# A change to a kernel

A Trainium2 kernel in raw Bass. Each change is traced through the code before it is run; then its result is given, and at the end why.

## The inputs

The reference program's inputs, by name, type and shape:

~~~text
L0_attn_hidden_states: float32 [1, 2048, 512]
L0_attn_w_in: float32 [1284, 512]
L0_attn_conv_w: float32 [768, 4]
L0_attn_conv_b: float32 [768]
L0_attn_A_log: float32 [4]
L0_attn_D: float32 [4]
L0_attn_dt_bias: float32 [4]
L0_attn_w_out: float32 [512, 512]
L0_attn_ln1_w: float32 [512]
L0_attn_ln2_w: float32 [512]
L0_attn_gate_w: float32 [1792, 512]
L0_attn_up_w: float32 [1792, 512]
L0_attn_down_w: float32 [512, 1792]
L0_ffn_qweight: int32 [512, 512]
L0_ffn_scales: float32 [512, 8]
L0_ffn_zeros: float32 [512, 8]
L0_ffn_lora_A: float32 [16, 512]
L0_ffn_lora_B: float32 [512, 16]
L0_ffn_bias: float32 [512]
~~~

## The kernel

This version passes the check below. Parts that the changes do not touch are left out, as marked.

~~~python
import itertools
from contextlib import ExitStack
import concourse.bass as bass
from concourse import mybir
ALU = mybir.AluOpType
ACT = mybir.ActivationFunctionType
F32 = mybir.dt.float32
F16 = mybir.dt.float16
BF16 = mybir.dt.bfloat16
I32 = mybir.dt.int32
AX_X = mybir.AxisListType.X
P = 128
# ... lines 13 to 23 left out
def build(nc, x_in, w_in_t, conv_w, conv_b, a_log, d_skip, dt_bias, w_out_t, ln1_w, ln2_w,
          gate_t, up_t, down_t, q_t, scales_t, zeros_t, lora_a, lora_b_t, bias, out):
    T, DM = x_in.shape
    KB = DM // P
# ... lines 28 to 34 left out
    INTER = gate_t.shape[1]
    RANK = lora_a.shape[0]
    ST = 512
    NS = T // ST
    CH = ST // P
    NCH = T // P
    PAIR = 2 * P
    NP = INTER // PAIR
    NC = 4
    assert ZB == H == KB == 4 and CB == 2 + H and NTAP == 4 and INTER % PAIR == 0
    LORA_SCALE = 1.0 / RANK
    ctx = ExitStack()
    with ctx:
        def sb(name, shape, dt=F32):
            return ctx.enter_context(nc.sbuf_tensor(name, shape, dt))
        def sem(name):
            return ctx.enter_context(nc.semaphore(name))
# ... lines 52 to 54 left out
        raw_gu = sb("raw_gu", [P, 2, KB, PAIR])
# ... lines 56 to 78 left out
        n1 = sb("n1", [P, DM])
# ... lines 80 to 103 left out
        s34 = stage[:, 4096:5120].rearrange("p (s k n) -> p s k n", s=2, k=2)
        s_tmp += [s34[:, n, :, :] for n in range(2)]
        def strassen_home(g, u, s_):
            return (g.rearrange("p (a k n) -> p a k n", a=2, k=KB), u.rearrange("p (a k n) -> p a k n", a=2, k=2),
                    s_.rearrange("p (a s k n) -> p a s k n", a=2, s=4, k=2))
        w_st = [strassen_home(n1[:, :].bitcast(F16), d_diag[:, :, :].rearrange("p h q -> p (h q)").bitcast(F16)[:, 0:512],
# ... lines 110 to 124 left out
        dw = raw_gu[:, :, :, :].rearrange("p g k n -> p (g k n)")[:, 0:NPC * NTAP * P].rearrange("p (b t q) -> p b t q", b=NPC, t=NTAP)
# ... lines 126 to 128 left out
        cT_all = raw_gu[:, :, :, :].rearrange("p g k n -> p (g k n)").bitcast(F16)
# ... lines 130 to 149 left out
        mx = sb("mx", [P, 2])
# ... lines 151 to 161 left out
        mxa3 = sb("mxa3", [P, 3])
        pw3 = sb("pw3", [P, 3])
# ... lines 164 to 168 left out
        sw3 = sb("sw3", [P, 3])
# ... lines 170 to 190 left out
        PS = ctx.enter_context(nc.psum_tensor("PS", [P, 8, 512], F32))
        B_P = (0, 1, 2)
        B_TA, B_TB, B_G, B_CS, B_YT, B_SS = range(2, 8)
        W_IN_PIECES = (slice(DI, DI + 2 * P), slice(DI + 2 * P, NPROJ), slice(0, DI))
        W_BANKS = ((4, 5), (6, 7))
        B_MAX = 6
        MAX_AT = (0, 2 * P)
        SLOTS = ((0, 1, 2), (3, 4), (5, 6, 7), (8, 9))
# ... lines 199 to 208 left out
        def bank(b):
            return PS[:, b, :]
        def heads(b):
            return PS[:, b, :].rearrange("p (h q) -> p h q", h=H)
# ... lines 213 to 225 left out
        e_max = sem("e_max"); e_maxT = sem("e_maxT"); e_max1 = sem("e_max1"); e_all = sem("e_all"); e_wsum = sem("e_wsum"); e_scale = sem("e_scale"); e_whi = sem("e_whi"); e_wlo = sem("e_wlo"); e_small = sem("e_small"); e_fhi = sem("e_fhi"); e_flo = sem("e_flo")
# ... lines 227 to 244 left out
        e_h2T, e_ncs, e_gu, e_tanh_g, e_silu_g, e_gated, e_gated_hi = (
            sem(n) for n in "e_h2T e_ncs e_gu e_tanh_g e_silu_g e_gated e_gated_hi".split())
        e_T, e_thi, e_tlo, e_norm, e_sadd, e_add, e_dn, e_ev, e_p1, = (
            sem(n) for n in "e_T e_thi e_tlo e_norm e_sadd e_add e_dn e_ev e_p1 ".split())
        e_gated_lo, e_down, e_acc, e_w_gu0, e_w_gu1d, e_w_hi, e_fold, e_mk = (
            sem(n) for n in "e_gated_lo e_down e_acc e_w_gu0 e_w_gu1d e_w_hi e_fold e_mk".split())
        e_scx, e_wscale, e_dsx, e_descale, e_c_var, e_c_rstd, e_c_scale = (
# ... lines 252 to 257 stand in the diff
        def put(key, done, b=None):
            b = next(turn) if b is None else b
            PLAN[key] = b, freed[b]
            freed[b] = done
        def put_proj(i, q):
            put(("proj", i, q), (e_conv, i * CB + q + 1) if q < CB else (e_sz, i * ZB + q - CB + 1))
        for q in range(NPL):
            put_proj(0, q)
            if q in (3, 5):
                c = NF + (q - 3) // 2
                put(("f", c), (e_x1, c + 1))
        for c in range(NCH):
            i, j = divmod(c, CH)
# ... lines 271 to 277 stand in the diff
                put(("gu", j, 0), (e_gated, j + 1), B_P[0])
                put(("gu", j, 1), (e_gated, j + 1), B_P[1])
            put(("w", c), (e_x2, c + 1), None if i + 1 < NS else B_P[2])
            if i + 1 < NS:
                for q in SLOTS[j][1:]:
                    put_proj(i + 1, q)
        PLAN["mx", 1] = B_SS, (e_state, NCH)
        def gu_bank(p, n, g):
            return PLAN["gu", n, g][0] if p == 0 and n < EARLY_GU else 2 * (n % 2) + g
        NU = (NP - 1) * 4
        UNITS = [(p, x, u) for p in range(1, NP)
# ... lines 289 to 292 left out
        DOWNS = [(0, c) for c in range(2 * CH, NCH)] + [(p, c) for p in range(1, NP - 1) for c in range(NCH)]
# ... lines 294 to 309 left out
        def downs_of(m):
            n = (4, 2, 1, 1)[m] if m < 4 else 4
            first = (0, 4, 6, 7)[m] if m < 4 else 8 + 4 * (m - 4)
            return list(range(first, first + n))
# ... lines 314 to 338 left out
        def _(sp_):
# ... lines 340 to 367 left out
            def load_pair(p):
                cols = bass.ds(p * PAIR, PAIR)
                if p > 1:
                    sp_.wait_ge(e_w_gu1d, p * 2 - 1)
                sp_.dma_start(raw_gu[:, 0, :, :], gate_v[:, :, cols]).then_inc(s_raw, 16)
                sp_.dma_start(raw_gu[:, 1, :, :], up_v[:, :, cols]).then_inc(s_raw, 16)
                if p > 1:
                    sp_.wait_ge(e_w_gu1d, p * 2)
                sp_.dma_start(raw_d[:, :, :], down_t[cols, :].rearrange("(b p) n -> p b n", p=P)).then_inc(s_raw, 16)
# ... lines 377 to 409 left out
            for c in range(NCH):
# ... lines 411 to 413 left out
                if c == 3 * CH + 1:
                    sp_.wait_ge(e_w_gu1d, 2)
# ... lines 416 to 422 left out
            for p in range(2, NP):
# ... lines 424 to 439 left out
        def _(po):
            n_self = [0]
            def chain(ins):
                n_self[0] += 1
                ins.then_inc(e_pool, 1)
# ... lines 445 to 464 left out
            def scan_c(c, j):
                cols = slice(j * P, (j + 1) * P)
# ... lines 467 to 469 left out
                po.tensor_tensor(xbc[s][:, 2:CB, cols], xbc[s][:, 2:CB, cols], ecs[:, j % 2, :, :], ALU.mult).then_inc(e_Cdec, 1)
# ... lines 471 to 565 left out
            def t_op(q, n):
# ... lines 567 to 580 left out
                elif n == 2:
                    po.tensor_tensor(t1, t3, t1, ALU.subtract).then_inc(e_T, 1)
# ... lines 583 to 585 left out
                elif n == 4:
                    po.wait_ge(e_T, 4 * q + 1)
                    po.tensor_tensor(t3, t2_, t3, ALU.subtract).then_inc(e_T, 1)
                elif n == 5:
                    po.wait_ge(e_T, 4 * q + 2)
                    po.tensor_tensor(t2_, t2_, t1, ALU.subtract).then_inc(e_T, 1)
# ... lines 592 to 594 left out
                else:
                    po.wait_ge(e_T, 4 * q + 3)
                    po.tensor_tensor(t4, t2_, t4, ALU.subtract).then_inc(e_T, 1)
            def s_adds(p):
                base = (p - 1) * 4
                a11, a12, a21, a22 = (raw_gu[:, g, k:k + 2, :] for g in range(2) for k in (0, 2))
# ... lines 601 to 605 left out
                po.tensor_tensor(s_tmp[2], a11, a21, ALU.subtract).then_inc(e_sadd, 1)
                po.wait_ge(e_sadd, base + 1)
                po.tensor_tensor(s_tmp[1], s_tmp[0], a11, ALU.subtract).then_inc(e_sadd, 1)
                po.wait_ge(e_sadd, base + 3)
                po.tensor_tensor(s_tmp[3], a12, s_tmp[1], ALU.subtract).then_inc(e_sadd, 1)
# ... lines 611 to 627 left out
            def unit(m):
# ... lines 629 to 632 left out
                if p + 1 < NP and n == 2:
# ... lines 634 to 658 left out
        def _(ac):
            def hi0(c, j):
                ac.wait_ge(e_x_scale, c + 1)
                if 0 < c <= NF:
                    ac.wait_ge(e_n0_tr, c)
                if c == NF:
                    ac.wait_ge(s_h1[1], 16)
                elif c > NF:
                    ac.wait_ge(s_n0T, (c - NF) * 16)
                for dst in ((n0[:, :],) if c < NF else (n0[:, :], n0_p[:, 0, :])):
                    last = ac.activation(dst, x_t[:, j, :], ACT.Identity, scale=r0[:, c:c + 1], bias=b0[:, c:c + 1])
                last.then_inc(e_n0_hi, 1)
            def tc0(c):
# ... lines 672 to 674 left out
                ac.activation(nT32[c % 2].rearrange("p k t -> p (k t)"), bank(B_TA), ACT.Copy).then_inc(e_n0T, 1)
# ... lines 676 to 688 left out
            def hi2(c, j):
# ... lines 690 to 692 left out
                ac.activation(h2n_p[:, 0, :], x2[:, j % 2, :], ACT.Copy, scale=r2[:, c:c + 1]).then_inc(e_h2_hi, 1)
# ... lines 694 to 700 left out
            def scan1(c, j):
                s = j % 2
                ac.wait_ge(e_xB_tr, c + 1)
                if c - 1 > 0:
                    ac.wait_ge(e_dstate, c - 1)
                ac.activation(tm[:, s, :, :], PS[:, B_TB, 0:2 * P].rearrange("p (a t) -> p a t", a=2), ACT.Copy).then_inc(e_xB_T, 1)
# ... lines 707 to 722 left out
            def scan2(c, j):
                s = j % 2
                ac.wait_ge(e_wv, c + 1)
                for h in range(H):
                    last = ac.activation(xds[:, s, h, :], tm[:, s, 0, :], ACT.Copy, scale=wv[:, s, h:h + 1])
                last.then_inc(e_xds, 1)
            def hi_gu(x):
                for g in range(2):
                    last = ac.activation(w_gu[0][:, g, :, x * P:(x + 1) * P], raw_gu[:, g, :, x * P:(x + 1) * P], ACT.Copy, scale=sw3[:, g:g + 1])
                return last
            def cut_a():
                ac.wait_ge(e_wscale, 1)
                hi_gu(0).then_inc(e_w_hi, 1)
# ... lines 736 to 742 left out
            def build_dw(b):
                for k in range(NTAP):
                    last = ac.activation(dw[:, b, k, :], ident[:, :], ACT.Copy, scale=cw[:, b, k:k + 1])
                last.then_inc(e_dw, 1)
            def conv_pre(b):
# ... lines 748 to 750 left out
                ac.activation(pre[:, w, 0:NTAP - 1], hist[:, b, :], ACT.Copy)
                ac.activation(pre[:, w, NTAP - 1:], bank(PLAN["proj", 0, b][0]), ACT.Copy).then_inc(e_conv, 1)
                ac.wait_ge(e_conv, b + 1)
                ac.activation(hist[:, b, :], pre[:, w, ST:], ACT.Copy).then_inc(e_hist, 1)
# ... lines 755 to 760 left out
            def conv(i, b):
# ... lines 762 to 767 left out
                ac.activation(pre[:, w, 0:NTAP - 1], hist[:, b, :], ACT.Copy)
                ac.activation(pre[:, w, NTAP - 1:], src, ACT.Copy)
# ... lines 770 to 772 left out
                ac.activation(hist[:, b, :], pre[:, w, ST:], ACT.Copy).then_inc(e_hist, 1)
# ... lines 774 to 778 left out
            def tanh_z(i, h):
                if i * ZB + h > 0:
                    ac.wait_ge(e_sz, i * ZB + h)
                ac.wait_ge(e_proj, i * NPL + CB + h + 1)
                ac.activation(th[:, 1, :], bank(PLAN["proj", i, CB + h][0]), ACT.Tanh, scale=d_ih[:, :]).then_inc(e_tanh_z, 1)
# ... lines 784 to 786 left out
            def slot_a(i, q):
                if q < CB:
                    conv(i, q)
                else:
                    tanh_z(i, q - CB)
# ... lines 792 to 794 left out
            def w_in_hi(piece):
                for k in range(KB):
                    last = ac.activation(w_in[0][:, k, piece], raw_in[:, k, piece], ACT.Copy, scale=lsw[:, k:k + 1])
                last.then_inc(e_whi, 1)
            def fold(g):
                if g == 0:
                    ac.wait_ge(s_raw, 48)
                for k in range(KB):
                    last = ac.activation(raw_gu[:, g, k, :], raw_gu[:, g, k, :], ACT.Copy, scale=ln2[:, k:k + 1])
                last.then_inc(e_fold, 1)
            def step(c):
                i, j = divmod(c, CH)
                a = c + 2 * CH
                if c > 0:
                    i_late, late = (c - 1) // CH + 1, SLOTS[(c - 1) % CH][1:]
                if c + 1 < NCH:
                    scan_ecs(c + 1, (c + 1) % CH)
                    scan1(c + 1, (c + 1) % CH)
                if c > 0 and i_late < NS:
                    for q in late[1:]:
                        slot_a(i_late, q)
                    slot_b(i_late, late[0])
                if a + 1 < NCH:
                    hi0(a + 1, (a + 1) % CH)
                if c > 0 and i_late < NS:
                    for q in late[1:]:
                        slot_b(i_late, q)
                if c > 0:
# ... lines 823 to 828 stand in the diff
                    scan2(c + 1, (c + 1) % CH)
                if c == 3 * CH:
                    t_his(0, 0, 1, 2, 3)
                renorm(c)
# ... lines 833 to 839 stand in the diff
                else:
                    gate_a(0, j)
                    gate_b(0, j)
                square(c, j)
                if i + 1 < NS:
                    slot_a(i + 1, SLOTS[j][1])
                if c in (2 * CH - 2, 2 * CH - 1):
# ... lines 847 to 851 left out
            def prologue():
                conv_pre(0)
                hi1(4, 0)
                for k in range(KB):
                    ac.activation(w_ffn[0][:, k, :], wf[:, k, :], ACT.Copy, scale=sw[:, 0:1]).then_inc(e_fhi, 1)
                conv_pre(1)
                hi0(6, 2)
# ... lines 859 to 863 left out
                hi1(5, 1)
                conv_post(1)
                hi0(7, 3)
                conv(0, 3)
                conv_post(2)
                conv(0, 4)
                tanh(0, 3)
# ... lines 871 to 885 stand in the diff
                ac.wait_ge(s_win[k], 16)
                ac.activation(stage[:, :].bitcast(BF16)[:, k * NPROJ:(k + 1) * NPROJ], raw_in[:, k, :], ACT.Abs, accum_out=mxk[:, k:k + 1]).then_inc(e_wsum, 1)
            ac.dma_start(zt[0:NG, :], zeros_t).then_inc(s_la, 16)
            ac.wait_ge(e_szero, 1)
            ac.dma_start(sel_rows[R_LORA:R_LORA + RANK, :], lora_a).then_inc(s_la, 16)
            ac.dma_start(al[:, :], a_log.broadcast_to([P, H])).then_inc(s_head, 16)
            ac.dma_start(ln1[:, :], ln1_w).then_inc(s_head, 16)
            ac.dma_start(cw[:, :, :], conv_w.rearrange("p (b t) -> p b t", b=CB)).then_inc(s_head, 16)
            hi0(0, 0)
            tc0(0)
            hi0(1, 1)
# ... lines 897 to 901 left out
            hi0(2, 2)
# ... lines 903 to 906 left out
            hi0(3, 3)
# ... lines 908 to 912 left out
            hi0(4, 0)
# ... lines 914 to 917 left out
            hi0(5, 1)
# ... lines 919 to 922 left out
            def dn_hi(p):
                ac.activation(w_dn[p % 2][:, 0, :, :], raw_d[:, :, :], ACT.Copy, scale=sw3[:, 2:3]).then_inc(e_w_hi, 1)
# ... lines 925 to 927 left out
            def norm(p, part):
                if part == 0:
                    ac.wait_ge(e_wscale, p + 1)
                for n in ((0, 1, 2), (3, 4, 5), (6, 7))[part]:
                    src = raw_gu[:, n // KB, n % KB, :]
                    last = ac.activation(src, src, ACT.Copy, scale=lsw3[:, n:n + 1])
                if part == 2:
                    last.then_inc(e_norm, 1)
            def hi_st(p, x, part):
                cols = slice(x * P, (x + 1) * P)
# ... lines 938 to 944 stand in the diff
                    ac.activation(s_[:, 0, 0, :, :], s_tmp[0][:, :, cols], ACT.Copy)
                    return ac.activation(s_[:, 0, 1, :, :], s_tmp[1][:, :, cols], ACT.Copy)
                return ac.activation(s_[:, 0, 2:4, :, :], s34[:, :, :, cols], ACT.Copy)
            def st_a(p, part):
                if part == 0:
                    if p > 1:
                        ac.wait_ge(e_gu, 2 * NS + 7 * (last_unit(p - 1, 0) + 1))
                    else:
                        ac.wait_ge(e_wo, NCH)
                last = hi_st(p, 0, part)
                if part == 2:
                    last.then_inc(e_w_hi, 1)
            def st_b(p, part):
# ... lines 958 to 963 left out
                if part == 2:
                    last.then_inc(e_w_hi, 1)
# ... lines 966 to 968 left out
            def t_hi(q, r_):
# ... lines 970 to 975 left out
                ac.activation(t_home(q, 0, r_), t_sum(q, r_), ACT.Copy).then_inc(e_thi, 1)
# ... lines 977 to 987 left out
            def hi_s(m, ab):
# ... lines 989 to 997 left out
                ac.activation(m_of(p, x)[:, 0, i, :], (c22 if ab else u3)[m % 2], ACT.Copy).then_inc(e_gated_hi, 1)
            def copy_p1(m):
# ... lines 1000 to 1004 left out
                ac.activation(p1s, p_bank(m, IP1), ACT.Copy).then_inc(e_p1, 1)
            def evict(d):
# ... lines 1007 to 1013 left out
                ac.activation(d_tmps[d % 3], bank(d_bank(d)), ACT.Copy, scale=d_d[:, p % 3:p % 3 + 1]).then_inc(e_ev, 1)
# ... lines 1015 to 1021 left out
            def gate_b(p, n):
                k = order_of(p)[n]
                ac.wait_ge(e_gated, n + 1)
                ac.activation(m_of(p, k // NS)[:, 0, k % NS, :], gp[:, n % 2, :], ACT.Copy).then_inc(e_gated_hi, 1)
# ... lines 1026 to 1035 left out
            for part in range(3):
                st_a(1, part)
# ... lines 1038 to 1044 left out
            def weight_work(p, n, part):
                if n == 0 and p > 1:
                    st_b(p, part)
                elif p + 1 < NP:
                    if n == 2:
                        norm(p + 1, part)
                    if n == 3:
                        st_a(p + 1, part)
# ... lines 1053 to 1102 left out
        def _(ve):
            n_self = [0]
            def chain(ins):
                n_self[0] += 1
                ins.then_inc(e_dve, 1)
                ve.wait_ge(e_dve, n_self[0])
            def link(ins, s, count):
                ins.then_inc(s, 1)
                ve.wait_ge(s, count)
# ... lines 1112 to 1119 left out
            def power_of_two(pw_, sw_, top, link_):
                link_(ve.tensor_scalar(top, top, TINY, None, ALU.max))
                link_(ve.tensor_scalar(pw_.bitcast(I32), top.bitcast(I32), 0x7F800000, None, ALU.bitwise_and))
                link_(ve.tensor_scalar(sw_.bitcast(I32), pw_.bitcast(I32), 0x7F800000, None, ALU.bitwise_xor))
                link_(ve.tensor_scalar(sw_, sw_, 2.0 ** (W_TOP - 1), None, ALU.mult))
            def stats(src, mv, stat, e_link, base, e_ve):
                link(ve.bn_stats(stat, src), e_link, base + 1)
                link(ve.bn_aggr(mv[:, 0:2], stat), e_link, base + 2)
# ... lines 1128 to 1132 left out
            def prep0(c, j):
                ve.wait_ge(s_x[j], (c * 1 + (CH - j)) * (16 // CH))
                stats(x_t[:, j, :], mv0[:, c, :], st6[:, 0, :], e_x_bn, c * 2, e_x_var)
# ... lines 1136 to 1139 left out
            def ffn_weight(k):
                s_, z = W_BANKS[k % 2]
                ve.wait_ge(s_q[k], 16)
                ve.wait_ge(e_parts, k + 1)
                chain(ve.scalar_tensor_tensor(wf[:, k, :], bank(s_), LORA_SCALE, q_raw[:, k, :], ALU.mult, ALU.mult))
                ve.scalar_tensor_tensor(wf[:, k, :], bank(z), LORA_SCALE, wf[:, k, :], ALU.mult, ALU.add).then_inc(e_wf, 1)
            def ffn_max():
# ... lines 1147 to 1149 left out
                ve.tensor_reduce(mx[:, 0:1], mxf[:, :], AX_X, ALU.max).then_inc(e_max, 1)
            def max_row(n):
                ve.wait_ge(e_maxT, n + 1)
                ve.tensor_reduce(mx1[:, n:n + 1], PS[0:1, B_MAX, MAX_AT[n]:MAX_AT[n] + P], AX_X, ALU.max).then_inc(e_max1, 1)
            def max_all(n):
                ve.wait_ge(e_all, n + 1)
                chain(ve.tensor_copy(mxa[:, n:n + 1], PS[:, B_MAX, MAX_AT[n] + P:MAX_AT[n] + P + 1]))
            def ffn_scale():
                max_all(0)
                power_of_two(pw[:, 0:1], sw[:, 0:1], mxa[:, 0:1], chain)
                ve.sem_inc(e_scale, 1)
                chain(ve.tensor_scalar(d_f[:, :], pw[:, 0:1], 0.5 * 2.0 ** -W_TOP / ACT_SCALE, None, ALU.mult))
            def ffn_lo():
                for k in range(KB):
                    ve.wait_ge(e_fhi, k + 1)
                    ve.scalar_tensor_tensor(w_ffn[1][:, k, :], wf[:, k, :], sw[:, 0:1], w_ffn[0][:, k, :],
                                            ALU.mult, ALU.subtract).then_inc(e_flo, 1)
            def w_in_bound():
# ... lines 1168 to 1170 left out
                ve.tensor_reduce(mx[:, 1:2], mxk[:, :], AX_X, ALU.max, apply_absolute_value=True).then_inc(e_max, 1)
            def w_in_scale():
                max_all(1)
                power_of_two(pw[:, 1:2], sw[:, 1:2], mxa[:, 1:2], chain)
# ... lines 1175 to 1187 left out
            def w_in_lo(n):
                ve.wait_ge(e_whi, n + 1)
                piece = W_IN_PIECES[n]
                for k in range(KB):
                    last = ve.scalar_tensor_tensor(w_in[1][:, k, piece], raw_in[:, k, piece], lsw[:, k:k + 1], w_in[0][:, k, piece],
                                                   ALU.mult, ALU.subtract)
                last.then_inc(e_wlo, 1)
            def lo(pair_, src):
                return ve.tensor_tensor(pair_[:, 1, :], src, pair_[:, 0, :], ALU.subtract)
            def lo0(c, j):
                ve.wait_ge(e_n0_hi, c + 1)
                lo(n0_p, n0[:, :]).then_inc(e_n0_lo, 1)
# ... lines 1200 to 1202 left out
            def lo2(c):
                ve.wait_ge(e_h2_hi, c + 1)
                ve.scalar_tensor_tensor(h2n_p[:, 1, :], x2[:, c % 2, :], r2[:, c:c + 1], h2n_p[:, 0, :],
                                        ALU.mult, ALU.subtract).then_inc(e_h2_lo, 1)
            def x1_stats(c, j, b):
                ve.wait_ge(e_ffn, c + 1)
                ve.wait_ge(*biased(c))
                link(ve.scalar_tensor_tensor(chunk_of(xs, c), bank(b), 0.5 / ACT_SCALE if c < NF else d_f[:, :], x_t[:, j, :], ALU.mult, ALU.add),
                     e_x1, c + 1)
                stats(chunk_of(xs, c), mv1[:, c, :], st6[:, 1, :], e_x1_bn, c * 2, e_x1_var)
            def cut_decay(i, k):
                base = i * 3
                rows = PS[:, B_TB, ROW_AT:ROW_AT + P]
                if k == 0:
                    ve.wait_ge(e_cs_col, i + 1)
                    ve.tensor_copy(cs_b[0:K_CS, :], rows[0:K_CS]).then_inc(e_cs_cut, 1)
                    ve.tensor_scalar(ncs[:, i % 2, :], PS[:, B_TB, COL_AT:COL_AT + NT], -1.0, None, ALU.mult).then_inc(e_ncs, 1)
                elif k == 1:
                    ve.wait_ge(e_cs_cut, base + 1)
                    ve.tensor_tensor(cs_r[0:3 * NT, :], rows[0:3 * NT], cs_b[0:3 * NT, :], ALU.subtract).then_inc(e_cs_cut, 1)
# ... lines 1223 to 1225 left out
                else:
                    ve.wait_ge(e_cs_cut, base + 3)
                    ve.tensor_tensor(cs_b[0:NT, :], cs_r[0:NT, :], cs_b[0:NT, :], ALU.subtract).then_inc(e_cs_b, 1)
# ... lines 1229 to 1232 left out
            def scan1(c, j):
                s = j % 2
                ve.wait_ge(e_G, c + 1)
                ve.wait_ge(e_Ld, c + 1)
                if c - 1 > 0:
                    ve.wait_ge(e_Y, c - 1)
                for h in range(H):
                    last = ve.scalar_tensor_tensor(S[:, s, h, :], heads(B_G)[:, h, :], dt[:, (c // CH) % 2, j * H + h:j * H + h + 1], Ld[:, h, :],
                                                   ALU.mult, ALU.mult)
                last.then_inc(e_S, 1)
            def gate_y(c, j):
                cols = slice(j * P, (j + 1) * P)
# ... lines 1245 to 1247 left out
                y = szs[(c // CH) % 2][:, :, cols]
                ve.scalar_tensor_tensor(y, heads(B_YT), d_ih[:, :], y, ALU.mult, ALU.mult).then_inc(e_y, 1)
            def advance(c, j):
# ... lines 1251 to 1253 left out
                for h in range(H):
                    last = ve.scalar_tensor_tensor(state[:, h, :], state[:, h, :], ecs[:, s, h, P - 1:P], heads(B_SS)[:, h, :],
# ... lines 1256 to 1263 left out
            def taps(i, b, beside=None):
# ... lines 1265 to 1267 left out
                for k in range(NTAP - 1):
                    if k > 0:
                        ve.wait_ge(e_tapx, base + k)
                    ins = ve.scalar_tensor_tensor(xbc[i % 2][:, b, :], pre[:, w, k:k + ST], cw[:, b, k:k + 1], xbc[i % 2][:, b, :],
                                                  ALU.mult, ALU.add)
                    ins.then_inc(e_tapx if k < NTAP - 2 else e_taps, 1)
# ... lines 1274 to 1278 left out
            def silu_z(i, h):
                ve.wait_ge(e_tanh_z, i * ZB + (h + 1))
                ve.scalar_tensor_tensor(szs[i % 2][:, h, :], th[:, 1, :], 1.0, bank(PLAN["proj", i, CB + h][0]), ALU.add, ALU.mult).then_inc(e_sz, 1)
            def maximum_gu(g):
                ve.wait_ge(e_fold, g + 1)
                return ve.tensor_reduce(mx3[:, g:g + 1], raw_gu[:, g, :, :], mybir.AxisListType.XY, ALU.max, apply_absolute_value=True)
# ... lines 1285 to 1287 left out
            def bound_g(p, g):
                if g == 0:
                    ve.wait_ge(s_raw, (p + 1) * 48)
                ve.tensor_reduce(mk[:, g * KB:(g + 1) * KB], raw_gu[:, g, :, :], AX_X, ALU.max, apply_absolute_value=True).then_inc(e_mk, 1)
            def bounds(p):
                rows = mk[:, 0:2 * KB].rearrange("p (g k) -> p g k", g=2)
                ve.tensor_reduce(mx3[:, 2:3], raw_d[:, :, :], mybir.AxisListType.XY, ALU.max, apply_absolute_value=True)
                ve.wait_ge(e_mk, p * 2)
                chain(ve.tensor_tensor(rows, rows, ln2[:, :].unsqueeze(1).broadcast_to([P, 2, KB]), ALU.mult))
                ve.tensor_reduce(mx3[:, 0:2], rows, AX_X, ALU.max, apply_absolute_value=True).then_inc(e_max, 1)
            def mx_bank(p):
                return PLAN["mx", p][0] if p < 2 else B_MX
            def bound_row(p):
# ... lines 1301 to 1315 stand in the diff
                ve.sem_inc(e_wscale, 1)
            def lo_gu(x):
                cols = slice(x * P, (x + 1) * P)
                for g in range(2):
                    last = ve.scalar_tensor_tensor(w_gu[1][:, g, :, cols], raw_gu[:, g, :, cols], sw3[:, g:g + 1], w_gu[0][:, g, :, cols],
                                                   ALU.mult, ALU.subtract)
                return last
            def cut_a():
# ... lines 1324 to 1350 stand in the diff
            def t_los(q, *rows):
                for r_ in rows:
                    t_lo(q, r_)
            def softplus(i, k):
                base = i * N_SP
                v, m, u, s1, s2, q = (sp[:, n, :] for n in range(6))
                def rep(t):
# ... lines 1358 to 1360 left out
                if k == 0:
                    ve.wait_ge(e_dt_mm, i + 1)
                    ve.scalar_tensor_tensor(four(v), four(PS[:, B_TB, DT_AT:DT_AT + NT]), d_i[:, :], rep(dtb), ALU.mult, ALU.add).then_inc(e_spx, 1)
# ... lines 1364 to 1399 left out
            def slot_a(i, q, beside=None):
                if q < CB:
                    taps(i, q, beside)
                else:
                    silu_z(i, q - CB)
# ... lines 1405 to 1407 left out
            def prologue():
                lo1(4, 0)
                ffn_lo()
                prep0(7, 3)
# ... lines 1412 to 1414 left out
                lo0(6, 2)
# ... lines 1416 to 1424 left out
                x1_stats(6, 2, PLAN["f", 6][0])
                lo0(7, 3)
                silu(0, 2)
                taps(0, 4)
                silu(0, 3)
                prep0(8, 0)
# ... lines 1431 to 1446 stand in the diff
                a = c + 2 * CH
                late = ()
                if c > 0:
                    i_late = (c - 1) // CH + 1
                    if i_late < NS:
                        late = SLOTS[(c - 1) % CH][1:]
# ... lines 1453 to 1457 left out
                if late:
                    slot_a(i_late, late[0], {1: 3, 2: 12}.get(j))
# ... lines 1460 to 1464 left out
                    for q in late[1:]:
                        slot_a(i_late, q, {1: 6}.get(j))
                    slot_b(i_late, late[0])
                if a < NCH:
                    x1_stats(a, a % CH, PLAN["f", a][0])
                for q in late[1:]:
                    slot_b(i_late, q)
                if a + 1 < NCH:
# ... lines 1473 to 1478 stand in the diff
                if c + 1 < NCH:
                    weights(c + 1, (c + 1) % CH)
                    scan1(c + 1, (c + 1) % CH)
                if c == 3 * CH:
                    t_los(0, 0, 1, 2, 3)
                if c == 3 * CH + 2:
# ... lines 1485 to 1494 left out
                if a + 2 < NCH:
                    prep0(a + 2, (a + 2) % CH)
# ... lines 1497 to 1507 left out
                if i + 1 < NS:
                    slot_a(i + 1, SLOTS[j][0], {1: 9}.get(j))
# ... lines 1510 to 1518 left out
                if i + 1 < NS:
                    slot_b(i + 1, SLOTS[j][0])
# ... lines 1521 to 1528 left out
            prep0(0, 0)
# ... lines 1530 to 1532 left out
            prep0(1, 1)
            ffn_weight(1)
            prep0(2, 2)
            ffn_weight(2)
            ffn_weight(3)
            prep0(3, 3)
            ffn_max()
            x1_stats(0, 0, B_P[0])
            max_row(0)
            x1_stats(1, 1, B_P[1])
            lo1(0, 0)
            prep0(4, 0)
            x1_stats(2, 2, B_P[0])
# ... lines 1546 to 1553 stand in the diff
            lo1(3, 3)
            w_in_lo(0)
            x1_stats(4, 0, B_P[0])
            small_scales()
            w_in_lo(1)
            x1_stats(5, 1, B_P[1])
            prep0(6, 2)
            def descale(p):
                back = 2.0 ** -W_TOP / ACT_SCALE
                ve.tensor_scalar(dgh[:, p % 2:p % 2 + 1], pw3[:, 0:1], 0.5 * back, None, ALU.mult)
                link(ve.tensor_scalar(d_tmp[:, :], pw3[:, 0:1], pw3[:, 1:2], pw3[:, 2:3], ALU.mult, ALU.mult), e_dsx, p + 1)
                ve.tensor_scalar(d_d[:, p % 3:p % 3 + 1], d_tmp[:, :], 0.5 * back * back / GATED_SCALE * 2.0 ** -W_TOP, None, ALU.mult).then_inc(e_descale, 1)
            def gate_up(p, n):
# ... lines 1567 to 1571 left out
                link(ve.scalar_tensor_tensor(gt[:, w, :], gt[:, w, :], 1.0, bank(gu_bank(p, n, 0)), ALU.add, ALU.mult), e_silu_g, s + 1)
                ve.scalar_tensor_tensor(gp[:, w, :], gt[:, w, :], GATED_SCALE, bank(gu_bank(p, n, 1)), ALU.mult, ALU.mult).then_inc(e_gated, 1)
            def gate_lo(p, n):
# ... lines 1575 to 1577 left out
                ve.tensor_tensor(lo_, gp[:, n % 2, :], hi, ALU.subtract).then_inc(e_gated_lo, 1)
# ... lines 1579 to 1597 left out
            def lo_s(m, ab):
# ... lines 1599 to 1601 left out
                ve.tensor_tensor(lo_, (c22 if ab else u3)[m % 2], hi, ALU.subtract).then_inc(e_gated_lo, 1)
            def unit(m):
# ... lines 1604 to 1607 left out
                    finish_b(m - 1)
                    lo_s(m - 1, 0)
                ve.wait_ge(e_p1, m + 1)
                ve.wait_ge(e_gu, 2 * NS + base + 2)
                ve.tensor_tensor(c11, p1s, p_bank(m, IP2), ALU.add).then_inc(e_add, 1)
                if m > 0:
                    lo_s(m - 1, 1)
# ... lines 1615 to 1620 stand in the diff
                ve.scalar_tensor_tensor(th_s[0], th_s[0], 1.0, c11, ALU.add, ALU.mult).then_inc(e_silu_g, 1)
                if m == NU - 1:
                    tail(0)
                ve.wait_ge(e_gu, 2 * NS + base + 4)
                ve.wait_ge(e_add, base + 2)
                ve.tensor_tensor(u3[k], u2, p_bank(m, IP7), ALU.add).then_inc(e_add, 1)
                if n == 0:
                    st_b(p)
                    dn_lo(p)
                if p + 1 < NP:
                    if n == 1:
                        bound_g(p + 1, 0)
# ... lines 1633 to 1648 stand in the diff
                    tail(2)
                    c_lo(0, 0)
                ve.wait_ge(e_gu, 2 * NS + base + 6)
                ve.wait_ge(e_add, base + 4)
                ve.tensor_tensor(u4, u4, p_bank(m, IP3), ALU.add).then_inc(e_add, 1)
                if m == NU - 1:
                    tail(3)
                    c_lo(1, 1)
                ve.wait_ge(e_gu, 2 * NS + base + 7)
                ve.tensor_tensor(u3[k], u3[k], p_bank(m, IP4), ALU.subtract).then_inc(e_add, 1)
                if p + 1 < NP and n == 1 and m > 1:
                    bound_row(p + 1)
            def tail(t):
                ve.wait_ge(e_down, 2 * CH + t + 1)
                ve.wait_ge(*added(DOWNS.index((NP - 2, t))))
                link(ve.scalar_tensor_tensor(chunk_of(xs, t), bank(tail_bank(t)), d_d[:, (NP - 1) % 3:(NP - 1) % 3 + 1], chunk_of(xs, t), ALU.mult, ALU.add),
# ... lines 1665 to 1668 left out
            def c_lo(c, k):
                ve.wait_ge(e_cn_hi, c + 1)
                lo(c_np[k], c_n[k]).then_inc(e_cn_lo, 1)
            def c_out(c, k):
                ve.wait_ge(e_cffn, c + 1)
                ve.wait_ge(e_c_bias, c + 1)
                if c >= NC:
# ... lines 1676 to 1681 stand in the diff
            gate_up(0, EARLY_GU + 1)
            gate_lo(0, EARLY_GU + 1)
            down(0)
            st_a(1)
            gate_up(0, EARLY_GU + 2)
            gate_lo(0, EARLY_GU + 2)
            t_los(2, 0, 1)
            down(1)
            t_los(2, 2, 3)
            gate_up(0, EARLY_GU + 3)
            gate_lo(0, EARLY_GU + 3)
            for m in range(NU):
                unit(m)
# ... lines 1695 to 1711 left out
        def _(pe):
            def product(out_, lhs, rhs, n_k, first=True, last=True):
                todo = [(k, a, b) for k in range(n_k) for a, b in PARTS]
                for n, (k, a, b) in enumerate(todo):
                    ins = pe.matmul(out_, lhs(a, b, k), rhs(a, b, k), start=first and n == 0, stop=last and n == len(todo) - 1)
                return ins
            def ffn_parts(k):
                s_, z = W_BANKS[k % 2]
                cols = slice(k * P, (k + 1) * P)
                if k >= 2:
                    pe.wait_ge(e_wf, k - 1)
                pe.matmul(bank(s_), sel_rows[:, cols], sc[:, :], start=True, stop=True)
                if k == 0:
                    pe.wait_ge(e_zs, 1)
                pe.matmul(bank(z), sel_rows[:, cols], w_rows[:, :], start=True, stop=True).then_inc(e_parts, 1)
# ... lines 1727 to 1733 left out
            def proj(i, q):
                b, freed = PLAN["proj", i, q]
                at = DI + q * P if q < CB else (q - CB) * P
                tokens = slice(i * ST, (i + 1) * ST)
# ... lines 1738 to 1748 left out
            def steps(i):
# ... lines 1750 to 1753 left out
                for j in range(CH):
                    last = product(PS[:, B_TB, DT_AT + j * H:DT_AT + (j + 1) * H],
# ... lines 1756 to 1758 left out
            def csm(i):
# ... lines 1760 to 1762 left out
                pe.matmul(PS[:, B_TB, COL_AT:COL_AT + NT], tri[:, :], dA[:, 0, 0:NT], start=True, stop=True)
                pe.matmul(PS[0:K_CS, B_TB, ROW_AT:ROW_AT + P], dA[:, :, :].rearrange("p r n -> p (r n)")[:, 0:K_CS], tri[:, :],
                          start=True, stop=True).then_inc(e_cs_col, 1)
            def s1(c):
                i, j = divmod(c, CH)
                cols = slice(j * P, (j + 1) * P)
# ... lines 1769 to 1779 left out
                for n in range(2):
                    last = pe.transpose(PS[:, B_TB, n * P:(n + 1) * P], xbc[i % 2][:, n, cols], ident[:, :])
# ... lines 1782 to 1788 left out
            def s1_bc(c):
                i, j = divmod(c, CH)
                cols = slice(j * P, (j + 1) * P)
# ... lines 1792 to 1795 left out
                pe.matmul(heads(B_G), xbc[i % 2][:, 1, cols], xbc[i % 2][:, 2:CB, cols], start=True, stop=True).then_inc(e_G, 1)
# ... lines 1797 to 1803 left out
            def s2_state(c, j):
                s = j % 2
                cols = slice(j * P, (j + 1) * P)
# ... lines 1807 to 1809 left out
                for h in range(H):
                    last = pe.matmul(heads(B_YT)[:, h, :], state[:, h, :], xbc[(c // CH) % 2][:, 2 + h, cols], start=False, stop=h == H - 1)
# ... lines 1812 to 1855 left out
            def bound_turn(p):
                pe.wait_ge(e_max, 2 + p + 1)
                if p < 2:
                    pe.wait_ge(*PLAN["mx", p][1])
                elif p == 2:
                    pe.wait_ge(e_acc, 2 * CH)
                else:
                    pe.wait_ge(e_wscale, p)
                b = PLAN["mx", p][0] if p < 2 else B_MX
                pe.transpose(PS[0:3, b, 0:P], mx3[:, :], ident[:, :]).then_inc(e_maxT, 1)
            def bound_spread(p):
                b = PLAN["mx", p][0] if p < 2 else B_MX
                pe.wait_ge(e_max1, 2 + p + 1)
                pe.matmul(PS[:, b, P:P + 3], ones3[:, :], mdg[:, :], start=True, stop=True).then_inc(e_all, 1)
            def step(c):
# ... lines 1871 to 1881 left out
                if c + 1 < NCH:
                    s1_bc(c + 1)
                if i + 1 < NS:
                    proj(i + 1, SLOTS[j][0])
                    if j == 0:
                        steps(i + 1)
                    if j == 2 and c < 2 * CH:
# ... lines 1889 to 1898 stand in the diff
                    for q in SLOTS[j][1:]:
                        proj(i + 1, q)
            def keep_warm(n):
                for _ in range(n):
                    pe.matmul(bank(B_SS), junk[:, 0:P], junk[:, :], start=True, stop=True)
            def first_t0(c):
                pe.wait_ge(e_n0_hi, c + 1)
                if c > 0:
                    pe.wait_ge(e_n0T, c)
                for k in range(KB):
                    last = pe.transpose(PS[:, B_TA, k * P:(k + 1) * P], n0[:, k * P:(k + 1) * P], ident[:, :])
# ... lines 1910 to 1919 left out
            def max_turn(n):
                pe.wait_ge(e_max, n + 1)
                pe.transpose(PS[0:1, B_MAX, MAX_AT[n]:MAX_AT[n] + P], mx[:, n:n + 1], ident[:, :]).then_inc(e_maxT, 1)
            def max_spread(n):
                pe.wait_ge(e_max1, n + 1)
                pe.matmul(PS[:, B_MAX, MAX_AT[n] + P:MAX_AT[n] + P + 1], tri[0:1, :], mx1[0:1, n:n + 1], start=True, stop=True).then_inc(e_all, 1)
# ... lines 1926 to 1954 left out
            def gate_up(p, n):
                k = order_of(p)[n]
                i, x = k % NS, k // NS
                if n == 0:
                    pe.wait_ge(e_w_gu0, 1)
                if k == NS:
                    pe.wait_ge(e_w_gu1d, 1)
# ... lines 1962 to 1978 left out
            def gated_product(b, p, c):
                i, t = divmod(c, CH)
                cols = slice(t * P, (t + 1) * P)
                pe.wait_ge(e_w_gu1d, p * 2 + 2)
                pe.wait_ge(*tile_lo(p, i))
                return product(bank(b), lambda a, b_, kb: m_of(p, kb)[:, a, i, cols], lambda a, b_, kb: w_dn[p % 2][:, b_, kb, :], 2)
            def down(i):
                for t in range(CH):
# ... lines 1987 to 1989 left out
                    if n == CH - 1:
                        pe.wait_ge(e_wscale, 2)
                    gated_product(4 + t, 0, n).then_inc(e_down, 1)
            gate_up(0, EARLY_GU)
            bound_spread(1)
# ... lines 1995 to 2005 left out
            def seventh(m, idx):
                p, x, u = UNITS[m]
                g, up_, s_ = w_st[x]
# ... lines 2009 to 2018 left out
                lhs, rhs = {
                    IP1: (lambda a, k: g[:, a, k, :], lambda a, k: h2_part(a, k, i)),
                    IP2: (lambda a, k: g[:, a, k + 2, :], lambda a, k: h2_part(a, k + 2, i)),
                    IP6: (lambda a, k: s_[:, a, 1, k, :], lambda a, k: tt[a][:, T2, k, :]),
                    IP7: (lambda a, k: s_[:, a, 2, k, :], lambda a, k: tt[a][:, T3, k, :]),
                    IP5: (lambda a, k: s_[:, a, 0, k, :], lambda a, k: tt[a][:, T1, k, :]),
                    IP3: (lambda a, k: s_[:, a, 3, k, :], lambda a, k: h2_part(a, k + 2, i + 1)),
                    IP4: (lambda a, k: up_[:, a, k, :], lambda a, k: tt[a][:, T4, k, :]),
                }[idx]
                product(p_bank(m, idx), lambda a, b, k: lhs(a, k), lambda a, b, k: rhs(b, k), 2).then_inc(e_gu, 1)
# ... lines 2029 to 2035 stand in the diff
                seventh(m, IP1)
                if p + 1 < NP and m % 4 == 2:
                    bound_spread(p + 1)
                seventh(m, IP2)
# ... lines 2040 to 2045 stand in the diff
                if m == NU - 1:
                    down_tail(0)
                seventh(m, IP7)
                if len(ds) > 1:
                    down_in_unit(ds[len(ds) // 2])
                if m == NU - 1:
# ... lines 2052 to 2060 left out
                if p + 1 < NP and m % 4 == 1:
                    bound_turn(p + 1)
                seventh(m, IP4)
            def down_tail(t):
                if t == 0:
                    pe.wait_ge(e_wscale, NP)
# ... lines 2067 to 2076 left out
                gated_product(tail_bank(t), NP - 1, t).then_inc(e_down, 1)
# ... lines 2078 to 2127 left out
~~~

## The check

Each version is built for the chip and then run in the instruction-level simulator with its race detector on. The run must end, and the outputs must be finite and agree with the reference within bounds. A version can fail by a data race, a semaphore race, a deadlock, NaN or inf, wrong values, a read of memory that it has not written, or a refusal by the build. The simulator fills memory that was never written with NaN and refuses most reads of bytes that still belong to an earlier tile.

## Change 1, to the kernel above

~~~diff
--- before.py
+++ after.py
@@ -252,6 +252,7 @@
             sem(n) for n in "e_scx e_wscale e_dsx e_descale e_c_var e_c_rstd e_c_scale".split())
         e_cn_hi, e_cn_lo, e_cffn, e_c_bias, e_out, e_c_bn = (
             sem(n) for n in "e_cn_hi e_cn_lo e_cffn e_c_bias e_out e_c_bn".split())
+        W_HI_G = [4 * p - 1 for p in range(NP)]
         PLAN = {}
         freed = {B_P[0]: (e_x1, NF - 1), B_P[1]: (e_x1, NF), B_P[2]: (e_n0T, NF)}
         turn = itertools.cycle((B_P[2], B_P[0], B_P[1]))
@@ -271,7 +272,7 @@
             if c + 2 * CH < NCH:
                 put(("f", c + 2 * CH), (e_x1, c + 2 * CH + 1))
             if c == 2 * CH + 2:
-                put(("mx", 0), (e_wscale, 1))
+                put(("mx", 0), (e_scx, 1))
             if i + 1 < NS:
                 put_proj(i + 1, SLOTS[j][0])
             else:
@@ -823,6 +824,8 @@
                     hi2(c - 1, (c - 1) % CH)
                 if c + 1 < NCH:
                     scan_decay(c + 1, (c + 1) % CH)
+                if j == 2 and i + 1 < NS:
+                    slot_a(i + 1, SLOTS[j][0])
                 if a < NCH:
                     hi1(a, a % CH)
                 if c + 1 < NCH:
@@ -833,7 +836,8 @@
                 if c == 3 * CH + 2:
                     t_his(1, 0, 1, 2, 3)
                 if i + 1 < NS:
-                    slot_a(i + 1, SLOTS[j][0])
+                    if j != 2:
+                        slot_a(i + 1, SLOTS[j][0])
                     slot_b(i + 1, SLOTS[j][0])
                     if j == 0:
                         sp_exp(i + 1)
@@ -871,15 +875,15 @@
                 hi1(6, 2)
                 conv(0, 5)
                 tanh(0, 4)
+                hi0(8, 0)
                 tanh_z(0, 0)
                 tanh(0, 5)
+                tanh_z(0, 1)
                 scan_ecs(0, 0)
                 scan1(0, 0)
                 scan_decay(0, 0)
-                hi0(8, 0)
+                tanh_z(0, 2)
                 hi1(7, 3)
-                tanh_z(0, 1)
-                tanh_z(0, 2)
                 scan2(0, 0)
                 tanh_z(0, 3)
             def w_in_sum(k):
@@ -938,7 +942,9 @@
                 g, u, s_ = w_st[x]
                 if part == 0:
                     ac.wait_ge(e_norm, p)
-                    ac.activation(g[:, 0, :, :], raw_gu[:, 0, :, cols], ACT.Copy)
+                    first = ac.activation(g[:, 0, :, :], raw_gu[:, 0, :, cols], ACT.Copy)
+                    if x == 0:
+                        first.then_inc(e_w_hi, 1)
                     return ac.activation(u[:, 0, :, :], raw_gu[:, 1, 2:4, cols], ACT.Copy)
                 if part == 1:
                     ac.wait_ge(e_sadd, p * 4)
@@ -1301,15 +1307,13 @@
                 ve.wait_ge(e_maxT, 2 + p + 1)
                 chain(ve.tensor_reduce(mr[:, :], PS[0:3, mx_bank(p), 0:P], AX_X, ALU.max))
                 ve.tensor_scalar(mdg[:, :], ident[0:3, 0:3], mr[:, :], None, ALU.mult).then_inc(e_max1, 1)
+            def scale_link(p, n):
+                return lambda ins: link(ins, e_scx, p * 5 + next(n))
+            def scale_read(p):
+                ve.wait_ge(e_all, 2 + p + 1)
+                scale_link(p, itertools.count(1))(ve.tensor_copy(mxa3[:, :], PS[:, mx_bank(p), P:P + 3]))
             def scales(p):
-                n = [0]
-                def lk(ins):
-                    n[0] += 1
-                    link(ins, e_scx, p * 5 + n[0])
-                ve.wait_ge(e_all, 2 + p + 1)
-                lk(ve.tensor_copy(mxa3[:, :], PS[:, mx_bank(p), P:P + 3]))
-                power_of_two(pw3[:, :], sw3[:, :], mxa3[:, :], lk)
-                assert n[0] == 5
+                power_of_two(pw3[:, :], sw3[:, :], mxa3[:, :], scale_link(p, itertools.count(2)))
                 if p > 0:
                     l3 = lsw3[:, :].rearrange("p (g k) -> p g k", g=2)
                     chain(ve.tensor_tensor(l3, sw3[:, 0:2].unsqueeze(2).broadcast_to([P, 2, KB]), ln2[:, :].unsqueeze(1).broadcast_to([P, 2, KB]), ALU.mult))
@@ -1324,27 +1328,34 @@
                 ve.wait_ge(e_w_hi, 1)
                 lo_gu(0).then_inc(e_w_gu0, 1)
             def dn_lo(p):
-                ve.wait_ge(e_w_hi, p * 3 + 2)
+                ve.wait_ge(e_w_hi, W_HI_G[p] + 3)
                 hi, lo_ = (w_dn[p % 2][:, a, :, :] for a in range(2))
                 ve.scalar_tensor_tensor(lo_, raw_d[:, :, :], sw3[:, 2:3], hi, ALU.mult, ALU.subtract).then_inc(e_w_gu1d, 1)
             def cut_b():
                 ve.wait_ge(e_w_hi, 2)
                 lo_gu(1).then_inc(e_w_gu1d, 1)
                 dn_lo(0)
-            def lo_st(x):
+            def lo_g(x):
+                cols = slice(x * P, (x + 1) * P)
+                g = w_st[x][0]
+                return ve.tensor_tensor(g[:, 1, :, :], raw_gu[:, 0, :, cols], g[:, 0, :, :], ALU.subtract)
+            def lo_sums(x):
                 cols = slice(x * P, (x + 1) * P)
                 g, u, s_ = w_st[x]
-                ve.tensor_tensor(g[:, 1, :, :], raw_gu[:, 0, :, cols], g[:, 0, :, :], ALU.subtract)
-                ve.tensor_tensor(u[:, 1, :, :], raw_gu[:, 1, 2:4, cols], u[:, 0, :, :], ALU.subtract)
                 for n in range(2):
                     ve.tensor_tensor(s_[:, 1, n, :, :], s_tmp[n][:, :, cols], s_[:, 0, n, :, :], ALU.subtract)
-                return ve.tensor_tensor(s_[:, 1, 2:4, :, :], s34[:, :, :, cols], s_[:, 0, 2:4, :, :], ALU.subtract)
+                ve.tensor_tensor(s_[:, 1, 2:4, :, :], s34[:, :, :, cols], s_[:, 0, 2:4, :, :], ALU.subtract)
+                return ve.tensor_tensor(u[:, 1, :, :], raw_gu[:, 1, 2:4, cols], u[:, 0, :, :], ALU.subtract)
+            def st_g(p):
+                ve.wait_ge(e_w_hi, W_HI_G[p])
+                lo_g(0).then_inc(e_w_gu0, 1)
             def st_a(p):
-                ve.wait_ge(e_w_hi, p * 3)
-                lo_st(0).then_inc(e_w_gu0, 1)
+                ve.wait_ge(e_w_hi, W_HI_G[p] + 1)
+                lo_sums(0).then_inc(e_w_gu0, 1)
             def st_b(p):
-                ve.wait_ge(e_w_hi, p * 3 + 1)
-                lo_st(1).then_inc(e_w_gu1d, 1)
+                ve.wait_ge(e_w_hi, W_HI_G[p] + 2)
+                lo_g(1)
+                lo_sums(1).then_inc(e_w_gu1d, 1)
             def t_lo(q, r_):
                 ve.wait_ge(e_thi, 4 * q + r_ + 1)
                 ve.tensor_tensor(t_home(q, 1, r_), t_sum(q, r_), t_home(q, 0, r_), ALU.subtract).then_inc(e_tlo, 1)
@@ -1431,16 +1442,16 @@
                 taps(0, 5)
                 x1_stats(7, 3, PLAN["f", 7][0])
                 silu(0, 4)
+                lo0(8, 0)
                 silu_z(0, 0)
                 silu(0, 5)
+                silu_z(0, 1)
+                prep0(9, 1)
                 lo1(6, 2)
-                lo0(8, 0)
                 weights(0, 0)
-                silu_z(0, 1)
+                silu_z(0, 2)
+                scan1(0, 0)
                 lo1(7, 3)
-                silu_z(0, 2)
-                prep0(9, 1)
-                scan1(0, 0)
                 silu_z(0, 3)
             def step(c):
                 i, j = divmod(c, CH)
@@ -1473,6 +1484,8 @@
                     lo0(a + 1, (a + 1) % CH)
                 if a < NCH and not gate_mid:
                     gate_y(c, j)
+                if c == 2 * CH + 2:
+                    scale_read(0)
                 if c > 0:
                     lo2(c - 1)
                 advance(c, j)
@@ -1546,8 +1559,8 @@
             lo1(1, 1)
             ffn_scale()
             w_in_bound()
+            max_row(1)
             x1_stats(3, 3, B_P[1])
-            max_row(1)
             prep0(5, 1)
             w_in_scale()
             lo1(2, 2)
@@ -1615,6 +1628,7 @@
                 ve.wait_ge(e_gu, 2 * NS + base + 3)
                 ve.tensor_tensor(u2, p1s, p_bank(m, IP6), ALU.add).then_inc(e_add, 1)
                 if p + 1 < NP and n == 2 and m > 2:
+                    scale_read(p + 1)
                     scales(p + 1)
                     descale(p + 1)
                 ve.wait_ge(e_tanh_g, 2 * NS + 2 * m + 1)
@@ -1633,16 +1647,19 @@
                         bound_g(p + 1, 1)
                         bounds(p + 1)
                     if n == 3:
-                        st_a(p + 1)
+                        st_g(p + 1)
                 if m == NU - 1:
                     tail(1)
                 ve.wait_ge(e_gu, 2 * NS + base + 5)
                 ve.tensor_tensor(u4, u2, p_bank(m, IP5), ALU.add).then_inc(e_add, 1)
                 ve.wait_ge(e_add, base + 3)
                 ve.tensor_tensor(c22[k], u3[k], p_bank(m, IP5), ALU.add).then_inc(e_add, 1)
+                if p + 1 < NP and n == 3:
+                    st_a(p + 1)
                 if m == 1:
                     bound_row(2)
                     t_los(3, 0, 1, 2, 3)
+                    scale_read(2)
                     scales(2)
                     descale(2)
                 if m == NU - 1:
@@ -1676,6 +1693,7 @@
                     ve.wait_ge(s_o[k], (c // NC) * 16)
                 ve.scalar_tensor_tensor(o_t[k], bank(k), d_f[:, :], chunk_of(xs, c), ALU.mult, ALU.add).then_inc(e_out, 1)
             gate_up(0, EARLY_GU)
+            scale_read(1)
             scales(1)
             descale(1)
             gate_lo(0, EARLY_GU)
@@ -1889,10 +1907,11 @@
                         csm(i + 1)
                 else:
                     gate_up(0, j)
+                if c == 2 * CH + 2:
+                    bound_spread(0)
                 w(c)
                 if c == 2 * CH + 2:
                     csm(i + 1)
-                    bound_spread(0)
                 if c == NCH - 1:
                     bound_turn(1)
                 if i + 1 < NS:
@@ -2029,7 +2048,7 @@
             def unit(m):
                 p, x, u = UNITS[m]
                 if x == 0:
-                    pe.wait_ge(e_w_gu0, p + 1)
+                    pe.wait_ge(e_w_gu0, 2 * p)
                 else:
                     pe.wait_ge(e_w_gu1d, p * 2 + 1)
                 ds = downs_of(m)
@@ -2040,6 +2059,8 @@
                 down_in_unit(ds[0])
                 if p == 1:
                     pe.wait_ge(e_tlo, 8 * (u + 1))
+                if x == 0:
+                    pe.wait_ge(e_w_gu0, 2 * p + 1)
                 seventh(m, IP6)
                 if len(ds) > 2:
                     down_in_unit(ds[1])
~~~

### Trace

1. The diff, hunk by hunk.
 - `W_HI_G = [4 * p - 1 ...]` holds new thresholds for e_w_hi.
 - `PLAN["mx", 0]` is freed by (e_scx, 1) instead of (e_wscale, 1).
 - ACT `step`: at j == 2, `slot_a(i + 1, SLOTS[j][0])` moves ahead of hi1.
 - ACT `prologue`: hi0(8, 0), tanh_z(0, 1) and tanh_z(0, 2) move.
 - `hi_st`: for x == 0, the g copy adds one e_w_hi increment.
 - `scales` is split into `scale_read` (mxa3, e_scx) and the rest.
 - `dn_lo`, `st_a` and `st_b` get new thresholds. `lo_st` splits into `lo_g` and `lo_sums`, and `st_g` is new; e_w_gu0 and e_w_gu1d are touched.
 - DVE `prologue` is reordered. `scale_read(0)` joins step 10, taking CH = 4.
 - `max_row(1)` moves ahead of x1_stats(3, 3).
 - DVE `unit`: scale_read(p + 1) and scale_read(2) are added, st_g(p + 1) takes the place of st_a(p + 1), and st_a(p + 1) comes later.
 - DVE final section: `scale_read(1)` precedes scales(1).
 - PE `step`: bound_spread(0) precedes w(c).
 - PE `unit`: waits e_w_gu0 at 2 * p, then at 2 * p + 1 before IP6.

2. e_w_hi. ACT cut_a gives 1. The DVE's cut_b waits for 2 and dn_lo(0) waits for -1 + 3 = 2, as before, so pair 0 contributes 2. For pair 1 the new g copy gives 3, st_a part 2 gives 4, st_b part 2 gives 5 and dn_hi gives 6. The DVE thresholds are W_HI_G[1] = 3, then 4, 5 and 6. Pair 2 starts at 7. st_b calls with x = 1 and gets no extra increment, by `if x == 0:`. The thresholds agree.

3. Does the early g increment let `lo_g(0)` overwrite weights that PE still reads? `st_a(p, part)` on ACT waits `e_gu, 2 * NS + 7 * (last_unit(p - 1, 0) + 1)` in part 0, before `hi_st`. The increment follows that wait, so the old x = 0 readers are done. This closes.

4. Does st_b still release raw_gu correctly? `load_pair(p)` waits `e_w_gu1d, p * 2 - 1`. In st_b the increment sits on the u subtraction of `lo_sums(1)`, the last instruction of the group, and the VectorE queue is strict FIFO. lo_g(1) precedes it. No early release.

5. The split of `scales`. scale_link(p, count(1)) makes the copy e_scx p*5 + 1. power_of_two links four times, with counts 2 to 5. The sum is 5 per pair, as the removed assert had it. scale_read(0) in step 10, scale_read(1) before scales(1), scale_read(2) before scales(2), and scale_read(p + 1) for m > 2 each precede their printed scales calls. The call of scales(0) is left out. The mxa3 reuse is on one engine, with links between.

6. The freed mx bank. The rotation is mx, proj(3, SLOTS[2][0]), w(10), then the next proj, so that next proj in the same step takes the mx bank and waits for e_scx 1. PE issues bound_spread(0) before w(10), and the next proj comes after both. The DVE copy gives e_scx 1 after `ve.wait_ge(e_all, 3)`. The copy is the last read of that bank region, so freeing there is sufficient. The DVE's call of bound_row(0) is in left-out lines, so its position relative to scale_read(0) is not settled by print.

7. The moved slots. ACT's prologue issues tanh_z 0, 1, 2, 3 in order, as e_tanh_z requires, and the DVE's silu_z stays 0, 1, 2, 3. tanh_z(0, 1) waits e_sz 1 from silu_z(0, 0), which comes after silu(0, 3), silu(0, 4) and lo0(8, 0). lo0(8, 0) waits e_n0_hi 9, and ACT issues hi0(8, 0) before tanh_z(0, 0). tanh_z(0, 2) waits e_sz 2, and silu_z(0, 1) needs only e_tanh_z 2. No printed cycle there.

8. max_row(1) needs e_maxT 2, that is, max_turn(1). The PE order around it is left out, so nothing is claimed.

9. e_w_gu0, incremented by the DVE only. Printed sources: cut_a `lo_gu(0).then_inc(e_w_gu0, 1)`, st_g, and st_a. PE's intended ladder is cut_a 1, st_g(1) 2, st_a(1) 3, st_g(2) 4, st_a(2) 5. That matches 2 * p and 2 * p + 1. Where is st_g(1) called?

10. `st_g` is a name that exists only in added lines, so every call is in the diff. The sole call is `st_g(p + 1)` in the DVE's unit under `n == 3`. UNITS starts with `for p in range(1, NP)`, so p + 1 is at least 2. The initial sequence reads `down(0)`, `st_a(1)`, `gate_up(0, EARLY_GU + 2)`, and so on, then `for m in range(NU): unit(m)`. The last diff hunk in that section adds only `scale_read(1)`. So st_g(1) is never issued. In the old code `st_a(1)` did the g subtraction through `lo_st(0)`; the new one does only `lo_sums(0)`.

11. Counts. cut_a gives 1 and st_a(1) gives 2. No further increment comes until st_g(2), inside the DVE's unit at p = 1, n == 3. PE unit 0 (p = 1, taking x = 0 as the first) waits e_w_gu0 at 2, which st_a(1) meets. It runs seventh IP1 and IP2, then reaches `pe.wait_ge(e_w_gu0, 2 * p + 1)` = 3.

12. Can the DVE reach st_g(2) first? DVE unit 0 takes e_p1 and IP2 (`2 * NS + base + 2`) and writes c11. It then waits `e_gu, 2 * NS + base + 3`, which IP6 of PE unit 0 supplies. IP6 stands behind PE's wait for 3. The DVE needs IP6, PE needs a third e_w_gu0, and that increment is in a later DVE unit. No other engine increments e_w_gu0 in print, and the name is bound to the DVE's lo work. The cycle holds on every schedule.

13. A second effect of the missing call: IP1 and IP2 of unit 0 read `g[:, 1]`, the upper half of n1's F16 view, never written with pair 1's low part. It holds older bytes of n1, a float32 buffer. Read as fp16, some could carry an all-ones exponent and put NaN or inf in PSUM before the stall. The last writer of n1 is left out, so its contents are not settled. Those bytes would otherwise be finite but wrong.

14. IP1 and IP2 use only g, and IP6, IP7, IP5, IP3 and IP4 use s_ or up_, so the split wait itself is placed correctly. No new operand is illegal: the added operations are VectorE copies and subtractions on existing homes.

15. Weighing. The certain fault is the absent st_g(1): e_w_gu0 stays at 2 while PE unit 0 asks for 3, and the DVE waits for PE. Stale fp16 bits turning into NaN just before that is possible, but depends on unseen contents. The forecast is a deadlock in the first Strassen unit, with NaN as the rival.

Verdict before the run: it deadlocks (chance of passing: 3 in 100).

### Result

The version produced NaN or inf.

~~~text
NonfiniteError: n1 has 229 nan elements, 1.397705078125%
~~~

## Trying a fix

Steps 10 and 13 found it: `st_g(1)` is never issued. The 229 NaN of `n1` are 1.3977% of 16384, one 128 by 128 block: old float32 bytes read as fp16 by IP1, before step 12's stall. The repair issues `st_g(1)` before `st_a(1)`.

~~~diff
--- before.py
+++ after.py
@@ -1701,4 +1701,5 @@
             gate_lo(0, EARLY_GU + 1)
             down(0)
+            st_g(1)
             st_a(1)
             gate_up(0, EARLY_GU + 2)
~~~

`st_g(1)` writes the low half of g and makes `e_w_gu0` 2; `st_a(1)` then makes it 3, matching PE's two waits for p = 1. Its own wait, `e_w_hi` at 3, comes from ACT's part 0, which the wait in `st_a(1)` already needs, so it adds no cycle. The remaining risk is a later unit, not reached before, where left-out ACT ordering could still hide a second fault. Chance of passing: 88 in 100.

The patched version passed the check.

The run confirms that the one added call is enough in the simulator; the patched version was not run on a chip. The patch cures the fault and gives up nothing of the change: the g part keeps its own count. No run showed the stall itself, since NaN ended the failing one first. That the bytes were "old float32 bytes" fits the count, but the last writer of `n1` is left out, so it is likely rather than shown.

## Why change 1 failed

By the code, each count on `e_w_gu0` must stand for a known group of writes. Before the change `st_a(1)` wrote all of the x = 0 low parts through `lo_st(0)` before its single increment, so PE's wait covered g. After it, the increment of `st_a(1)` fills the place meant for g. A chip would be harmed too, by the code: it would multiply stale bits, then PE would wait for 3 while the DVE waits for IP6 (not run).

The trace in hindsight. Steps 9 to 12 hold: they found the missing call and counted `e_w_gu0` correctly. The error is the ranking in steps 13 and 15. Step 13 saw the unwritten half read before the stall, yet said only that "some could carry an all-ones exponent", and step 15 called NaN "possible". The printed code allowed a firmer estimate: `n1 = sb("n1", [P, DM])` defaults to F32 and the view is F16. The low half-word of an ordinary float32 has nearly random bits, and as fp16 its exponent is all ones about once in 32. With thousands of them in a block, a NaN is practically sure if `n1` holds such data. The deadlock of step 12 is sound but comes second; the patched version has neither fault.

Step 3 is incomplete: the `e_gu` wait it quotes serves p > 1 only, and pair 1 waits `e_wo, NCH`.

To carry over. When one helper is split in two and its increments renumbered, list every call site of the old one, prologue included, and check that each part runs there; if a part is missing, see what a consumer released by the wrong increment reads before any stall.
